# A change to a kernel

A Trainium2 kernel in raw Bass. Each change is traced through the code before it is run; then its result is given, and at the end why.

## The inputs

The reference program's inputs, by name, type and shape:

~~~text
x: float32 [625, 768]
src: int32 [20625]
dst: int32 [20625]
L0_gnn_W: float32 [768, 768]
L0_gnn_b: float32 [768]
L0_mix_W_qkv: float32 [768, 2304]
L0_mix_W_proj: float32 [768, 768]
L0_mix_b_proj: float32 [768]
L0_mix_proj_mat: float32 [266, 64]
L0_ffn_gate_w: float32 [768, 16]
L0_ffn_gate_b: float32 [16]
L0_ffn_fc1_w: float32 [16, 768, 1536]
L0_ffn_fc1_b: float32 [16, 1536]
L0_ffn_ln_w: float32 [16, 1536]
L0_ffn_ln_b: float32 [16, 1536]
L0_ffn_fc2_w: float32 [16, 1536, 768]
L0_ffn_fc2_b: float32 [16, 768]
~~~

## The kernel

This version passes the check below. Parts that the changes do not touch are left out, as marked.

~~~python
import math
from contextlib import ExitStack
import concourse.bass as bass
from concourse import mybir
F32 = mybir.dt.float32
F32R = mybir.dt.float32r
BF16 = mybir.dt.bfloat16
F16 = mybir.dt.float16
I32 = mybir.dt.int32
U32 = mybir.dt.uint32
ALU = mybir.AluOpType
ACT = mybir.ActivationFunctionType
AX = mybir.AxisListType
N, D = 625, 768
TP, NT = 125, 5
C = D // 128
EDGES = 20625
ET = EDGES // TP
BUCKETS = NT * NT
# ... lines 20 to 29 left out
COUNT_BANKS = (BUCKETS + 3) // 4
H, HD, M = 12, 64, 266
# ... lines 32 to 34 left out
MC = 112
# ... lines 36 to 68 left out
def rsqrt(dve, link, y, v, eps, half, tmp):
# ... lines 70 to 72 left out
    for _ in range(3):
# ... lines 74 to 78 left out
        link(dve.scalar_tensor_tensor(out=y, in0=tmp, scalar=1.5, in1=y, op0=ALU.subtract, op1=ALU.mult))
def gps_kernel(nc, x, src, dst, gnn_w, gnn_b, w_qkv, w_proj, b_proj, proj_mat, gate_w, gate_b,
# ... lines 81 to 83 left out
    with ctx:
        base0 = (nc.sbuf_base + 31) // 32 * 32
        def at(name, offset, shape, dt=F32):
            return nc.alloc_sbuf_tensor_at(name, shape, dt, offset=base0 + offset)
# ... lines 88 to 90 left out
        w2hi = at("w2hi", 12 * KB6, [128, FC, D], F32R)
        w2lo = at("w2lo", 18 * KB6, [128, FC, D], F32R)
        w1raw = at("w1raw", 6 * KB6, [128, C, F])
        w2raw = at("w2raw", 18 * KB6, [128, FC, D])
        LOOP = 27 * KB6
        xg = at("xg", LOOP, [128, D])
# ... lines 97 to 101 left out
        ysb = at("ysb", LOOP + 27648, [128, D])
# ... lines 103 to 105 left out
        wraw = {"k": at("wk", 0, [128, C, D]), "v": at("wv", 18432, [128, C, D]),
                "q": at("wq", 150016, [128, C, D]), "h": at("wg", 55296, [128, C, D])}
        wlow = {"k": at("wklo", 0, [128, C, D], F32R), "v": at("wvlo", 18432, [128, C, D], F32R),
                "q": at("wqlo", 150016, [128, C, D], F32R), "h": at("wglo", 55296, [128, C, D], F32R)}
# ... lines 110 to 118 left out
        kvt = at("kvt", 80000, [TAILS, H, HD + 1])
        q1t = at("q1t", 83200, [128, 2, 4, TP])
        q1tt = at("q1tt", 144960, [TAILS, 2, TP])
        aot = at("aot", 73728, [128, C, N])
        xn = at("xn", 162560, [TP, NT, D])
        xhi = at("xhi", 88832, [128, C, N + 1], F32R)
        xlo = at("xlo", 73728, [128, C, N + 1], F32R)
        ao = at("ao", 88832, [TP, NT, D])
        hs = at("hs", 89088, [TP, NT, D])
        xn2 = at("xn2", 73728, [TP, NT, D])
        qt = at("qt", 104192, [128, C, N])
        xn2t = at("xn2t", 104448, [128, 2, C, TP])
        kt = at("kt", 119296, [128, C, N])
        q1 = [at("q1a", 119296, [TP, H, M]), at("q1b", 132128, [TP, H, M])]
        vext = at("vext", 134400, [TP, NT, H, HD + 1])
        adj = at("adj", 132128, [TP, BUCKETS * TP])
        hrow = at("hrow", 168448, [TP, NT, D])
        wp = at("wp", 150016, [128, C, D])
        xs = at("xs", 184320, [TP, NT, D])
        oh = at("oh", 88832, [128, RING, BATCH, TP, 2], BF16)
        ecode = at("ecode", 108832, [128, BATCHES * BATCH, 2], F16)
        offs = at("offs", 109600, [1, ET_TILES], I32)
        etab = at("etab", 145984, [128, ET_TILES, 2])
        eye = at("eye", 147488, [TP, 8 * TP], BF16)
        iota_r = at("iota_r", 149504, [128, TP, 2], F16)
        adjsum = at("adjsum", 104448, [TP, N])
        bias2 = at("bias2", 28864, [TP, 2, D], F32)
        iota_n = at("iota_n", 183808, [128, TP], F16)
        sq = at("sq", 193536, [128, 2, N])
        ehot = at("ehot", 104192, [TP, BUCKETS, ET], BF16)
        erun = at("erun", 150016, [TP, BUCKETS, ET], BF16)
        epos = at("epos", 36864, [TP, BUCKETS, ET])
        bias_f = at("bias_f", 53376, [128, (F + D) // 8])
        bias_s = at("bias_s", 36864, [128, 3, (F + D) // 8], BF16)
# ... lines 153 to 164 left out
        elast = mid("elast", [TP, BUCKETS])
        etot = mid("etot", [TP, BUCKETS], BF16)
        etiles = mid("etiles", [128, BUCKETS])
        eend = mid("eend", [128, BUCKETS])
        efrom = mid("efrom", [128, BUCKETS])
        etcmp = mid("etcmp", [128, 2, BUCKETS])
# ... lines 171 to 234 left out
        dinv = at("dinv", s0 + 2752, [TP, 5, NT])
# ... lines 236 to 273 left out
        T8 = [("c", c) for c in range(C)] + [("l", 0), ("l", 4)]
# ... lines 275 to 312 left out
        groups([("at",) + k for k in T8], R8)
# ... lines 314 to 320 left out
        two("gnn", 0, (0, 1))
        two("gnn", 1, (6, 7))
        two("x2", 0, (3, 4))
        two("gnn", 2, (0, 1))
        groups([("gate", 0)], [5])
        two("x2", 1, (3, 4))
        two("gnn", 3, (6, 7))
        two("x2", 2, (3, 4))
        two("x2", 3, (6, 7))
        two("gnn", 4, (6, 7))
# ... lines 331 to 336 left out
        def fill(pe, key):
            b, n = plan[key]
            if n > 1:
                pe.wait_ge(free[b], n - 1)
            return bank[b]
        def filled(last, key):
            last.then_inc(full[plan[key][0]], 1)
# ... lines 344 to 349 left out
        def sems(names):
            return [sem(n) for n in names.split()]
        ld_x = [sem(f"ld_x{i}") for i in range(NT)]
        ld_idx, ld_bias, ld_proj, ld_gate, ld_ln, ld_wp, ld_eb, ld_gb, ld_table, ld_edges, ld_offs, ld_bf = sems(
            "ld_idx ld_bias ld_proj ld_gate ld_ln ld_wp ld_eb ld_gb ld_table ld_edges ld_offs ld_bf")
        st_x1 = [sem(f"st_x1_{i}") for i in range(NT)]
        st_xn2 = [sem(f"st_xn2_{i}") for i in range(NT)]
        st_padrow, st_pad, st_slot, st_epad, st_offs, st_bias = sems(
            "st_padrow st_pad st_slot st_epad st_offs st_bias")
        st_edges = [sem(f"st_edges{n}") for n in range(IN_FLIGHT)]
        ld_w = {name: sem(f"ld_w_{name}") for name in "hvkq"}
        const_ok, route_const, sel_ok, dve_own, passed = sems("const_ok route_const sel_ok dve_own passed")
        iota_ok, norm_ok, xn_ok, xn_dve, xhi_ok, x_biased, h_scaled = sems("iota_ok norm_ok xn_ok xn_dve xhi_ok x_biased h_scaled")
        iota_r_ok, epad_ok, etot_ok, eslot_ok, eoffs_ok, bias_ok, eye_ok, oh_ready, oh_free, counted, adj_ok, adjsum_ok = sems(
            "iota_r_ok epad_ok etot_ok eslot_ok eoffs_ok bias_ok eye_ok oh_ready oh_free counted adj_ok adjsum_ok")
        half_hi, half_lo, vones_ok, sq_ok, sq_used, kmax_ok, kbias_ok, kexp_ok, k1_ok = sems(
            "half_hi half_lo vones_ok sq_ok sq_used kmax_ok kbias_ok kexp_ok k1_ok")
        qbias_ok, q1_ok, q1t_used, bsplit_zero = sems("qbias_ok q1_ok q1t_used bsplit_zero")
        gate_pad, shared_rows, shared_ok, xt_zero = sems("gate_pad shared_rows shared_ok xt_zero")
        x1_ok, xn2_ok, sc_ok, ex_ok, member_ok, slots_ok, btab_ok = sems(
            "x1_ok xn2_ok sc_ok ex_ok member_ok slots_ok btab_ok")
        ld_w1 = [sem(f"ld_w1_{u}") for u in range(C)]
        ld_w2 = [sem(f"ld_w2_{u}") for u in range(C)]
        w1_hi, w2_hi, w1_lo, w2_lo, w1_lo_pool, w2_lo_pool, w1_used, w2_used = sems(
            "w1_hi w2_hi w1_lo w2_lo w1_lo_pool w2_lo_pool w1_used w2_used")
        gidx_ok, gathered, x_turned, xthi_ok, xtlo_ok = sems("gidx_ok gathered x_turned xthi_ok xtlo_ok")
        fc1_ok, gelu_ok, ln_own, ln_ok, h_turned, v_scaled, hthi_ok, htlo_ok = sems(
            "fc1_ok gelu_ok ln_own ln_ok h_turned v_scaled hthi_ok htlo_ok")
        fc2_ok, y_ok, sidx_ok, scattered = sems("fc2_ok y_ok sidx_ok scattered")
        def done(eng, key):
            b, n = plan[key]
            eng.wait_ge(full[b], n)
        def taken(eng, key):
            b, n = plan[key]
            eng.wait_ge(free[b], n)
        def turn_tokens(pe, name, rows, ready):
            for kind, k in T8:
                ps = fill(pe, (name, kind, k))
                if kind == "c":
                    todo = [(k, i, i) for i in range(4)]
                else:
                    todo = [(c, 4, c - k) for c in range(k, min(C, k + 4))]
                for c, i, place in todo:
                    ready(i)
                    last = pe.transpose(ps[:, place * TP:(place + 1) * TP], rows[:, i, 128 * c:128 * c + 128], ident[0:TP, 0:TP])
                filled(last, (name, kind, k))
        def take_turned(act, name, to):
            for kind, k in T8:
                ps = read(act, (name, kind, k))
                if kind == "c":
                    ins = act.activation(to[:, k, 0:4 * TP], ps[:, 0:4 * TP], ACT.Copy)
                else:
                    n = min(C, k + 4) - k
                    ins = act.activation(to[:, k:k + n, 4 * TP:N],
                                         ps[:, 0:n * TP].rearrange("p (c t) -> p c t", t=TP), ACT.Copy)
                emptied(ins, (name, kind, k))
        def all_turned(eng, name):
            for kind, k in T8:
                taken(eng, (name, kind, k))
# ... lines 409 to 413 left out
        def split_high(act, name, s):
            act.wait_ge(ld_w[name], 16)
            act.activation(high_half(name, s)[:, :, :], wraw[name][:, :, 384 * s:384 * s + 384], ACT.Copy).then_inc(half_hi, 1)
        def split_low(dve, name, s):
            dve.wait_ge(half_hi, HALVES.index((name, s)) + 1)
            dve.tensor_tensor(wlow[name][:, :, 384 * s:384 * s + 384], wraw[name][:, :, 384 * s:384 * s + 384],
                              high_half(name, s)[:, :, :].bitcast(F32), ALU.subtract).then_inc(half_lo, 1)
# ... lines 421 to 424 left out
        def split_hi(act, second, e, units):
            for u in units:
                act.wait_ge((ld_w2 if second else ld_w1)[u], 16 * e + 16)
                act.activation(unit(w2hi if second else w1hi, second, u), unit(w2raw if second else w1raw, second, u),
                               ACT.Copy).then_inc(w2_hi if second else w1_hi, 1)
        def pools(second, u):
            return not second and u == POOL_W1
        def split_lo(eng, second, e, units):
            mine = eng.engine == mybir.EngineType.Pool
            low = (w2_lo_pool if mine else w2_lo) if second else (w1_lo_pool if mine else w1_lo)
            for u in units:
                if pools(second, u) == mine:
                    eng.wait_ge(w2_hi if second else w1_hi, C * e + u + 1)
                    eng.tensor_tensor(unit(w2lo if second else w1lo, second, u), unit(w2raw if second else w1raw, second, u),
                                      unit(w2hi if second else w1hi, second, u).bitcast(F32), ALU.subtract).then_inc(low, 1)
# ... lines 440 to 462 left out
        def _(sp):
# ... lines 464 to 469 left out
            def load_qkv(name, a):
                sp.dma_start(wraw[name][:, :, :], w_qkv.rearrange("(c p) n -> p c n", c=C)[:, :, a:a + D]).then_inc(ld_w[name], 16)
            for m in range(3):
                rows = min(MC, M - MC * m)
                for half in range(2):
                    sp.dma_start(prow[0:rows, m, HD * half:HD * half + HD],
                                 proj_mat[MC * m:MC * m + rows, :]).then_inc(ld_proj, 16)
            for n, of in enumerate((ln_w, ln_b)):
                sp.dma_start(lnrow[:, 2 * n:2 * n + 2, :],
                             of.rearrange("(t e) (c p) -> (e c) t p", t=2, c=FC)).then_inc(ld_ln, 16)
            load_qkv("v", 2 * D)
            load_qkv("k", D)
            sp.wait_ge(epad_ok, 1)
# ... lines 483 to 485 left out
            done(sp, ("xt", "l", 4))
            sp.wait_ge(eslot_ok, 2)
            load_qkv("q", 0)
            sp.wait_ge(eoffs_ok, 1)
            sp.dma_start(region_dram.rearrange("(p w) -> p w", p=128), eoffs[:, :]).then_inc(st_offs, 16)
            sp.wait_ge(bias_ok, 1)
            sp.dma_start(bias1_dram.rearrange("g e (j c) -> (e j) g c", j=8), bias_s[:, :, 0:F // 8]).then_inc(st_bias, 16)
            sp.dma_start(bias2_dram.rearrange("g e (j c) -> (e j) g c", j=8), bias_s[:, :, F // 8:]).then_inc(st_bias, 16)
            done(sp, ("sqq", 0))
# ... lines 495 to 500 left out
            def load(second, e, u):
                if second:
                    sp.dma_start(w2raw[:, 2 * u:2 * u + 2, :], fc2_units[bass.ds(e, 1), :, 2 * u:2 * u + 2, :]
                                 .rearrange("a p c n -> (a p) c n")).then_inc(ld_w2[u], 16)
                else:
                    sp.dma_start(w1raw[:, u, :], fc1_units[bass.ds(e, 1), :, u, :]
                                 .rearrange("a p n -> (a p) n")).then_inc(ld_w1[u], 16)
            done(sp, ("kv", H - 1))
            for u in range(C):
                load(False, 0, u)
            sp.dma_start(bias2[:, 0, :], row(gnn_b).broadcast_to([TP, D])).then_inc(ld_bias, 16)
            sp.dma_start(bias2[:, 1, :], row(b_proj).broadcast_to([TP, D])).then_inc(ld_bias, 16)
            done(sp, ("q1t", 4, H // 2 - 1))
            sp.wait_ge(st_offs, 16)
            sp.dma_start(offs[:, :], row(region_dram)[:, 0:ET_TILES]).then_inc(ld_offs, 16)
            for u in range(3):
                load(True, 0, u)
            sp.dma_start(xn2_dram[N:N + 1, :].rearrange("a (p c) -> (a p) c", p=128), xpad[:, :]).then_inc(st_padrow, 16)
            edges_stored(sp)
            sp.dma_start(etab[:, :, :].bitcast(I32), edge_dram.rearrange("(p w) a -> p w a", p=128)).then_inc(ld_edges, 16)
            sp.wait_ge(st_bias, 32)
            sp.wait_ge(bsplit_zero, 1)
            for g in range(3):
                sp.dma_start(bsplit[32 * g:32 * g + E, 0:F], bias1_dram[g, :, :]).then_inc(ld_eb, 16)
                sp.dma_start(bsplit[32 * g:32 * g + E, F:F + D], bias2_dram[g, :, :]).then_inc(ld_eb, 16)
            done(sp, ("pj", NT - 1, 1))
            sp.dma_start(gatew[:, 0:C * E].rearrange("p (c n) -> p c n", c=C),
                         gate_w.rearrange("(c p) n -> p c n", c=C)).then_inc(ld_gate, 16)
            sp.dma_start(gateb[:, :], row(gate_b).broadcast_to([TP, E])).then_inc(ld_gb, 16)
            sp.wait_ge(route_const, 2)
            sp.dma_start(table_dram.rearrange("(p w) a -> p w a", p=128), padt[:, :, :]).then_inc(st_pad, 16)
            for i in range(NT):
                sp.wait_ge(x1_ok, i + 1)
                sp.dma_start(out[TP * i:TP * i + TP, :], xs[:, i, :]).then_inc(st_x1[i], 16)
                if i == NT - 1:
                    load(True, 0, 3)
                sp.wait_ge(xn2_ok, i + 1)
                sp.dma_start(xn2_dram[TP * i:TP * i + TP, :], xn2[:, i, :]).then_inc(st_xn2[i], 16)
            for u in (4, 5):
                load(True, 0, u)
            sp.wait_ge(st_slot, 16 * TOPK * NT)
            sp.dma_start(table[:, :, :], table_dram.rearrange("(p w) a -> p w a", p=128)).then_inc(ld_table, 16)
            sp.wait_ge(btab_ok, 1)
            nb = sp.value_load(btab[0:1, LAST_OF, TW:TW + 1], min_val=NT + E - 1, max_val=BLOCKS)
            def load_first(j):
                with sp.If(entry(sp, LAST_OF, j, 1)):
                    e = entry(sp, EXPERT, j + 1, E - 1)
                    for u in range(C):
                        sp.wait_ge(w1_used, C * j + u + 1)
                        load(False, e, u)
            def load_second(j):
                with sp.If(entry(sp, NEW_BEFORE, j, 1)):
                    e = entry(sp, EXPERT, j - 1, E - 1)
                    for u in range(C):
                        sp.wait_ge(w2_used, C * j + u + 1)
                        load(True, e, u)
# ... lines 557 to 561 left out
        def _(pool):
            pool.iota(iota_i[:, :], [[1, TP]], base=0, channel_multiplier=0)
            pool.iota(etile_i[:, :], [[1, 2]], base=0, channel_multiplier=2).then_inc(iota_ok, 1)
            pool.memset(epad[:, :, :], -1.0).then_inc(epad_ok, 1)
# ... lines 566 to 573 left out
            pool.memset(xlo[:, :, N:N + 1].bitcast(F32), 0.0).then_inc(const_ok, 1)
            pool.wait_ge(const_ok, 1)
            pool.affine_select(out=ident[:, :], in_=ident[:, :], compare_op=ALU.not_equal, fill=1.0, base=0,
                               pattern=[[-1, 128]], channel_multiplier=1)
            pool.affine_select(out=prefix[:, :], in_=prefix[:, :], compare_op=ALU.is_ge, fill=0.0, base=-1,
                               pattern=[[1, 128]], channel_multiplier=-1)
            pool.affine_select(out=tri[:, :, :], in_=tri[:, :, :], compare_op=ALU.is_ge, fill=0.0, base=-1,
                               pattern=[[1, E], [-1, E]], channel_multiplier=0)
            pool.affine_select(out=diag[:, :], in_=diag[:, :], compare_op=ALU.is_ge, fill=0.0, base=0,
                               pattern=[[-TAIL, H]], channel_multiplier=1)
            pool.memset(sel2[0:64, 10:11], 0.5).then_inc(const_ok, 1)
            pool.wait_ge(const_ok, 2)
            pool.memset(sel2[64:128, 11:12], 0.5).then_inc(const_ok, 1)
            pool.wait_ge(const_ok, 3)
            pool.affine_select(out=diag[:, :], in_=diag[:, :], compare_op=ALU.is_ge, fill=0.0, base=TAIL - 1,
                               pattern=[[TAIL, H]], channel_multiplier=-1).then_inc(const_ok, 1)
            pool.wait_ge(const_ok, 4)
            pool.wait_ge(st_epad, 16)
            for k in range(ET):
                for n, (a, b) in enumerate(HALVES_OF_EDGES):
                    if k == a:
                        pool.wait_ge(eslot_ok, n + 1)
# ... lines 596 to 607 left out
            pool.affine_select(out=sharedf[:, :], in_=sharedf[:, :], compare_op=ALU.is_ge, fill=float(N), base=TP - 1,
# ... lines 609 to 613 left out
            pool.wait_ge(h_scaled, NT)
# ... lines 615 to 617 left out
            for g in range(3):
                pool.wait_ge(sel_ok, g + 1)
                pool.affine_select(out=selw[:, :], in_=selw[:, :], compare_op=ALU.not_equal, fill=1.0, base=-32 * g, pattern=[[-1, E]], channel_multiplier=1).then_inc(sel_ok, 1)
# ... lines 621 to 633 left out
            pool.sem_inc(gidx_ok, NT - 1)
            def gather(b):
                pool.tensor_copy(gidx[:, 0:1], table[:, bass.ds(b, 1), 0]).then_inc(gidx_ok, 1)
                pool.wait_ge(gidx_ok, b)
                pool.sem_inc(passed, 1)
# ... lines 639 to 645 left out
            def scatter(j):
                pool.wait_ge(sidx_ok, j)
                pool.wait_ge(y_ok, j + 1)
                pool.sem_inc(passed, 1)
# ... lines 650 to 705 left out
        def _(dve):
            link = Chain(dve, dve_own)
            def norm(rows, to, p, own):
                width = rows.shape[-1]
                step = 512 if width % 512 == 0 else 384
                parts = width // step
# ... lines 712 to 714 left out
                dve.sem_inc(passed, 1)
# ... lines 716 to 738 left out
            def bucket_totals():
                link(dve.tensor_copy(elast[:, :], erun[:, :, ET - 1]))
                dve.tensor_copy(etot[:, 0:1], elast[:, 0:1])
                dve.tensor_tensor(etot[:, 1:BUCKETS], elast[:, 1:BUCKETS], elast[:, 0:BUCKETS - 1], ALU.subtract).then_inc(etot_ok, 1)
# ... lines 743 to 752 left out
            def slots_of(a, b):
# ... lines 754 to 767 left out
                dve.tensor_copy(eslot[:, a:b], value).then_inc(eslot_ok, 1)
            def tile_regions():
# ... lines 770 to 778 left out
                dve.tensor_copy(eoffs[:, :], at_column).then_inc(eoffs_ok, 1)
            def split_biases():
# ... lines 781 to 785 left out
                dve.tensor_copy(bias_s[:, 2, :], bias_f[:, :]).then_inc(bias_ok, 1)
            def one_hots(n):
                if n >= RING:
                    dve.wait_ge(oh_free, n - RING + 1)
                dve.tensor_tensor(oh[:, n % RING, :, :, :], iota_r[:, :, :].unsqueeze(1).broadcast_to([128, BATCH, TP, 2]),
                                  ecode[:, BATCH * n:BATCH * n + BATCH, :].unsqueeze(2).broadcast_to([128, BATCH, TP, 2]),
                                  ALU.is_equal).then_inc(oh_ready, 1)
# ... lines 793 to 797 left out
            def x_lower(kind, k):
                dve.wait_ge(xhi_ok, T8.index((kind, k)) + 1)
# ... lines 800 to 810 left out
            dve.sem_inc(passed, 1)
# ... lines 812 to 820 left out
            dve.wait_ge(const_ok, 1)
# ... lines 822 to 839 left out
            def square(name, o):
# ... lines 841 to 847 left out
                of = kt if name == "k" else qt
                dve.tensor_tensor(sq[:, n % 2, :], of[:, o, :], of[:, o, :], ALU.mult).then_inc(sq_ok, 1)
# ... lines 850 to 867 left out
            dve.tensor_scalar(nbias[:, 2, :], nbias[:, 0, :], -1.0, kmax[0:TP, 1:2], ALU.mult, ALU.subtract).then_inc(kbias_ok, 1)
# ... lines 869 to 879 left out
            def q_bias(i, p):
# ... lines 881 to 885 left out
                dve.tensor_tensor(nbias[:, 3, n:n + 2], nbias[:, 3, n:n + 2], nbias[:, 1, n:n + 2],
                                  ALU.subtract).then_inc(qbias_ok, 1)
# ... lines 888 to 896 left out
            taken(dve, ("sqq", 0))
            for g in range(2):
                ps = read(dve, ("kvt", g))
                dve.wait_ge(const_ok, 4)
# ... lines 901 to 911 left out
            for i in range(NT):
                for p in range(H // 2):
# ... lines 914 to 917 left out
                    if p % 3 == 2:
# ... lines 919 to 922 left out
                        emptied(dve.tensor_tensor(
                            ao[:, i, 384 * g:384 * g + 384].rearrange("p (h d) -> p h d", h=6), sums[:, :, 0:HD],
                            rden[:, g, :].unsqueeze(2).broadcast_to([TP, 6, HD]), ALU.mult), ("o", i, g))
            all_turned(dve, "at")
            dve.tensor_copy(iota_r[:, :, :], iota_n[:, :].unsqueeze(2).broadcast_to([128, TP, 2])).then_inc(iota_r_ok, 1)
# ... lines 928 to 930 left out
            dve.tensor_copy(eye[:, 4 * TP:5 * TP], ident[0:TP, 0:TP]).then_inc(eye_ok, 1)
# ... lines 932 to 947 left out
            dve.tensor_copy(ecode[:, 0:ET_TILES, :], etab[:, :, :]).then_inc(iota_r_ok, 1)
            dve.wait_ge(iota_r_ok, 2)
# ... lines 950 to 960 left out
            dve.wait_ge(counted, 1)
            for n in range(1, COUNT_BANKS, 2):
                width = min(4, BUCKETS - 4 * n) * TP
                dve.tensor_copy(adj[:, 4 * TP * n:4 * TP * n + width], bank[n][0:TP, 0:width]).then_inc(adj_ok, 1)
            dve.wait_ge(adj_ok, COUNT_BANKS)
            link(dve.tensor_tensor(adjsum[:, :], adj[:, 0:N], adj[:, N:2 * N], ALU.add))
            for b in range(2, NT - 1):
                link(dve.tensor_tensor(adjsum[:, :], adjsum[:, :], adj[:, N * b:N * b + N], ALU.add))
            dve.tensor_tensor(adjsum[:, :], adjsum[:, :], adj[:, N * (NT - 1):], ALU.add).then_inc(adjsum_ok, 1)
            add_projection(4, 0)
            ps = read(dve, ("deg", 0))
            emptied(dve.tensor_copy(dinv[:, 0, :], ps[0:TP, 0:WIDE * NT].rearrange("p (i x) -> p i x", x=WIDE)[:, :, 0]), ("deg", 0))
            taken(dve, ("deg", 0))
            rsqrt(dve, link, dinv[:, 3, :], dinv[:, 0, :], 0.0, dinv[:, 1, :], dinv[:, 2, :])
            for i in range(NT):
                done(dve, ("h", i, 1))
                taken(dve, ("h", i, 0))
                taken(dve, ("h", i, 1))
                dve.tensor_scalar(hs[:, i, :], hrow[:, i, :], dinv[:, 3, i:i + 1], None, ALU.mult).then_inc(h_scaled, 1)
            add_projection(4, 1)
            split_lo(dve, False, 0, (4, 5))
            for s in range(2):
                for i in range(NT):
                    taken(dve, ("pj", i, s))
            def x1_and_norm(i):
                for s in range(2):
                    ps = read(dve, ("gnn", i, s))
                    part = xs[:, i, 384 * s:384 * s + 384]
                    emptied(dve.scalar_tensor_tensor(out=part, in0=ps[0:TP, 0:384], scalar=dinv[:, 3, i:i + 1], in1=part,
                                                     op0=ALU.mult, op1=ALU.add), ("gnn", i, s))
                taken(dve, ("gnn", i, 1))
                dve.sem_inc(x1_ok, 1)
                norm(xs[:, i, :], xn2[:, i, :], TP, link).then_inc(xn2_ok, 1)
            def x_low_shared():
                dve.wait_ge(xthi_ok, 1)
                dve.wait_ge(xt_zero, 1)
                dve.tensor_tensor(xtlo[:, :, 0:TP], xn2t[:, 0, :, :], xthi[:, :, 0:TP].bitcast(F32), ALU.subtract).then_inc(xtlo_ok, 1)
            def x_low(b):
                dve.wait_ge(xthi_ok, b + 1)
                dve.tensor_tensor(xtlo[:, 0:4, :].rearrange("p c t -> p (c t)"), tr_ps[0][:, :],
                                  xthi[:, 0:4, :].rearrange("p c t -> p (c t)").bitcast(F32), ALU.subtract)
                dve.tensor_tensor(xtlo[:, 4:6, :].rearrange("p c t -> p (c t)"), tr_ps[1][:, 0:256],
                                  xthi[:, 4:6, :].rearrange("p c t -> p (c t)").bitcast(F32), ALU.subtract).then_inc(xtlo_ok, 1)
            STEPS = 11
            def hidden_low(j, hi=hthi, lo=htlo):
                dve.wait_ge(hthi_ok, j)
                dve.tensor_tensor(lo[:, :, :].rearrange("p c t -> p (c t)"), hid[:, :],
                                  hi[:, :, :].rearrange("p c t -> p (c t)").bitcast(F32), ALU.subtract).then_inc(htlo_ok, 1)
# ... lines 1009 to 1016 left out
            def scores():
                for g in range(2):
                    taken(dve, ("gate", g))
                link(dve.memset(sc[:, :, 0:1], NEG))
                link(dve.tensor_reduce(mx[:, :], sc[:, :, :], AX.X, ALU.max))
                dve.tensor_tensor(sc[:, :, :], sc[:, :, :], mx[:, :].unsqueeze(2).broadcast_to([TP, NT, E]),
                                  ALU.subtract).then_inc(sc_ok, 1)
# ... lines 1024 to 1042 left out
            def take_places():
# ... lines 1044 to 1047 left out
                taken(dve, ("cnt", 0))
                taken(dve, ("pos", 0))
# ... lines 1050 to 1134 left out
        def _(act):
            act.wait_ge(const_ok, 1)
# ... lines 1137 to 1145 left out
            for n, (kind, k) in enumerate(T8):
                ps = read(act, ("xt", kind, k))
                if kind == "c":
                    act.activation(xhi[:, k, 0:4 * TP], ps[:, 0:4 * TP], ACT.Copy).then_inc(xhi_ok, 1)
                else:
                    m = min(C, k + 4) - k
                    act.activation(xhi[:, k:k + m, 4 * TP:N], ps[:, 0:m * TP].rearrange("p (c t) -> p c t", t=TP),
                                   ACT.Copy).then_inc(xhi_ok, 1)
# ... lines 1154 to 1188 left out
            def copy_keys(i):
                for h in range(H):
                    ps = read(act, ("ddk", i, h))
                    emptied(act.activation(kfeat[:, i, h, :], ps[0:TP, 0:M], ACT.Copy), ("ddk", i, h))
# ... lines 1193 to 1201 left out
            for i in range(NT):
                taken(act, ("ddk", i, H - 1))
# ... lines 1204 to 1219 left out
            def take_pair(i, p):
# ... lines 1221 to 1224 left out
                emptied(act.activation(q1t[:, n % 2, :, :], ps[:, 0:4 * TP].rearrange("p (m t) -> p m t", m=4), ACT.Copy),
                        ("q1t", i, p))
            def take_tail(i):
                ps = read(act, ("tail", i))
                if i >= 2:
                    done(act, ("o", i - 2, 1))
                emptied(act.activation(q1tt[:, i % 2, :], ps[0:TAILS, 0:TP], ACT.Copy), ("tail", i))
            for p in range(H // 2):
                q_exp(0, p)
            done(act, ("kv", H - 1))
            for i in range(NT):
                take_pair(i, 0)
                if i >= 1:
                    done(act, ("tail", i - 1))
                    for p in range(H // 2):
                        done(act, ("q1t", i - 1, p))
# ... lines 1241 to 1248 left out
            split_hi(act, False, 0, range(C - 2))
            act.wait_ge(x_biased, NT + 1)
            split_hi(act, False, 0, range(C - 2, C))
            act.wait_ge(counted, 1)
            for n in range(0, COUNT_BANKS, 2):
                width = min(4, BUCKETS - 4 * n) * TP
                act.activation(adj[:, 4 * TP * n:4 * TP * n + width], bank[n][0:TP, 0:width], ACT.Copy).then_inc(adj_ok, 1)
            def take_xn2(i):
                for s, n in ((0, 4), (1, 2)):
                    ps = read(act, ("x2", i, s))
                    emptied(act.activation(xn2t[:, i % 2, 4 * s:4 * s + n, :],
                                           ps[:, 0:n * TP].rearrange("p (c t) -> p c t", t=TP), ACT.Copy), ("x2", i, s))
            def x_high_shared():
                act.wait_ge(xt_zero, 1)
                for s in range(2):
                    taken(act, ("x2", 0, s))
                act.activation(xthi[:, :, 0:TP], xn2t[:, 0, :, :], ACT.Copy).then_inc(xthi_ok, 1)
# ... lines 1266 to 1270 left out
            def hidden_scale(j, e):
                act.wait_ge(h_turned, j)
                for c in range(FC):
                    last = act.activation(hid[:, 128 * c:128 * c + 128], tr_ps[c // 4][:, 128 * (c % 4):128 * (c % 4) + 128],
                                          ACT.Identity, scale=lnw[:, bass.ds(e, 1), c], bias=lnb[:, bass.ds(e, 1), c])
                last.then_inc(v_scaled, 1)
            def hidden_high(j, hi=hthi):
                act.wait_ge(v_scaled, j)
                act.activation(hi[:, :, :].rearrange("p c t -> p (c t)"), hid[:, :], ACT.Copy).then_inc(hthi_ok, 1)
# ... lines 1280 to 1283 left out
            def x_high(b):
                act.wait_ge(x_turned, b)
                act.activation(xthi[:, 0:4, :].rearrange("p c t -> p (c t)"), tr_ps[0][:, :], ACT.Copy)
                act.activation(xthi[:, 4:6, :].rearrange("p c t -> p (c t)"), tr_ps[1][:, 0:256], ACT.Copy).then_inc(xthi_ok, 1)
            def weigh(j):
                act.wait_ge(fc2_ok, j)
                act.wait_ge(sidx_ok, j)
                act.activation(ysb[:, 0:384], y_ps[0][:, 0:384], ACT.Copy, scale=sidx[:, 1:2].bitcast(F32))
                act.activation(ysb[:, 384:768], y_ps[1][:, 0:384], ACT.Copy, scale=sidx[:, 1:2].bitcast(F32)).then_inc(y_ok, 1)
            act.sem_inc(y_ok, 1)
# ... lines 1294 to 1296 left out
            done(act, ("gnn", NT - 1, 1))
# ... lines 1298 to 1306 left out
            done(act, ("gate", 1))
# ... lines 1308 to 1355 left out
        def _(pe):
            pe.wait_ge(const_ok, 3)
            for n in range(WARM):
                pe.transpose(bank[0][:, 0:128], ident[:, :], ident[:, :])
            turn_tokens(pe, "xt", xn, lambda i: pe.wait_ge(xn_dve, (i + 1) // 2) if i % 2 else pe.wait_ge(xn_ok, i // 2 + 1))
# ... lines 1361 to 1367 left out
            for m in range(3):
                rows = min(MC, M - MC * m)
# ... lines 1370 to 1384 left out
            def bucket_ranks():
                pe.wait_ge(etot_ok, 1)
# ... lines 1387 to 1430 left out
            taken(pe, ("pt", 0))
# ... lines 1432 to 1434 left out
            for o in range(C):
                columns_times("q", o, ("q", o - 1) if o else ("k", C - 1))
                if o == 0:
                    ps = fill(pe, ("kmx", 0))
                    pe.wait_ge(kmax_ok, 1)
                    filled(pe.matmul(ps[0:TP, 0:TP], kmax[0:TP, 0:1].broadcast_to([TP, TP]), ident[0:TP, 0:TP],
                                     start=True, stop=True), ("kmx", 0))
            pe.wait_ge(vones_ok, 1)
            for s in range(2):
                taken(pe, ("v", NT - 1, s))
            for g in range(2):
                ps = fill(pe, ("kvt", g))
# ... lines 1447 to 1451 left out
                filled(last, ("kvt", g))
# ... lines 1453 to 1455 left out
                for h in range(6 * g, 6 * g + 6):
                    ps = fill(pe, ("kv", h))
# ... lines 1458 to 1461 left out
                    filled(last, ("kv", h))
# ... lines 1463 to 1465 left out
            def turn_pair(i, p):
                ps = fill(pe, ("q1t", i, p))
# ... lines 1468 to 1470 left out
                filled(last, ("q1t", i, p))
            def attend(i, p):
                g = p // 3
                ps = fill(pe, ("o", i, g)) if p % 3 == 0 else bank[plan[("o", i, g)][0]]
                taken(pe, ("q1t", i, p))
# ... lines 1476 to 1481 left out
                if p % 3 == 2:
                    taken(pe, ("tail", i))
                    filled(pe.matmul(ps[0:TP, 0:6 * (HD + 1)], q1tt[:, i % 2, :], kvt[:, 6 * g:6 * g + 6, :], start=False, stop=True), ("o", i, g))
            for g in range(2):
                taken(pe, ("kvt", g))
            for h in range(H):
                taken(pe, ("kv", h))
            for i in range(NT):
                pe.wait_ge(q1_ok, 2 * i + 1)
                turn_pair(i, 0)
                for p in range(H // 2):
# ... lines 1493 to 1496 left out
                    if p == 2:
                        ps = fill(pe, ("tail", i))
                        filled(pe.transpose(ps[0:TAILS, 0:TP], q1tail[:, i % 2, :, :].rearrange("p h m -> p (h m)"),
                                            ident[0:TP, 0:TP]), ("tail", i))
                    for r in AHEAD[p] if i + 1 < NT else ():
                        project("ddq", qt, i + 1, 2 * r)
                        project("ddq", qt, i + 1, 2 * r + 1)
                    attend(i, p)
            for i in range(NT):
                for g in range(2):
                    taken(pe, ("o", i, g))
            pe.wait_ge(const_ok, 3)
            turn_tokens(pe, "at", ao, lambda i: None)
            all_turned(pe, "at")
            pe.wait_ge(ld_wp, 16)
            def counts_begin():
                pe.wait_ge(ld_offs, 16)
                pe.wait_ge(eye_ok, 1)
                taken(pe, ("pj", 1, 1))
                for n in range(COUNT_BANKS):
                    width = min(4, BUCKETS - 4 * n) * TP
                    own = [j for j in range(4) if (4 * n + j) % (NT + 1) == 0 and 4 * n + j < BUCKETS]
# ... lines 1519 to 1522 left out
            def count(a, b):
                for t in range(a, b):
# ... lines 1525 to 1528 left out
                    pe.wait_ge(oh_ready, t // BATCH + 1)
# ... lines 1530 to 1532 left out
                    if t % BATCH == BATCH - 1:
                        last.then_inc(oh_free, 1)
                if b == ET_TILES:
                    last_count = pe.matmul(bank[COUNT_BANKS - 1][0:TP, 0:TP], eye[:, 4 * TP:5 * TP], eye[:, 0:TP], start=False, stop=True,
                                           skip_group_check=True)
                    last_count.then_inc(counted, 1)
            def project_out(n):
                i, s = n // 2, n % 2
                if n == FIRST_BESIDE:
                    counts_begin()
                ps = fill(pe, ("pj", i, s))
                for c in range(C):
                    last = pe.matmul(ps[0:TP, 0:384], aot[:, c, TP * i:TP * i + TP], wp[:, c, 384 * s:384 * s + 384],
                                     start=c == 0, stop=c == C - 1)
                    if c == C - 1:
                        filled(last, ("pj", i, s))
                    if FIRST_BESIDE <= n < LAST_BESIDE and c % 2:
                        count(beside(n, c // 2), beside(n, c // 2 + 1))
            for n in range(2 * NT - 1):
                project_out(n)
            pe.wait_ge(adjsum_ok, 1)
            ps = fill(pe, ("deg", 0))
            for o in range(NT):
                last = pe.matmul(ps[0:TP, WIDE * o:WIDE * o + WIDE], adjsum[:, TP * o:TP * o + TP], ones[0:TP, :],
                                 start=True, stop=True)
            filled(last, ("deg", 0))
            project_out(2 * NT - 1)
            def messages(i):
                for s in range(2):
                    ps = fill(pe, ("gnn", i, s))
                    for b in range(NT):
                        pe.wait_ge(h_scaled, b + 1)
                        last = pe.matmul(ps[0:TP, 0:384], adj[:, TP * (NT * b + i):TP * (NT * b + i) + TP], hs[:, b, 384 * s:384 * s + 384],
                                         start=b == 0, stop=b == NT - 1)
                    filled(last, ("gnn", i, s))
            def turn_xn2(i):
                for s, n in ((0, 4), (1, 2)):
                    ps = fill(pe, ("x2", i, s))
                    pe.wait_ge(xn2_ok, i + 1)
                    for c in range(n):
                        last = pe.transpose(ps[:, c * TP:c * TP + TP], xn2[:, i, 128 * (4 * s + c):128 * (4 * s + c) + 128], ident[0:TP, 0:TP])
                    filled(last, ("x2", i, s))
            def gate(i):
                g, place = (0, i) if i < GATES_TOGETHER else (1, i - GATES_TOGETHER)
                ps = fill(pe, ("gate", g)) if place == 0 else bank[plan[("gate", g)][0]]
                for s in range(2):
                    taken(pe, ("x2", i, s))
# ... lines 1580 to 1582 left out
                if i in (GATES_TOGETHER - 1, NT - 1):
                    filled(last, ("gate", g))
# ... lines 1585 to 1608 left out
            def fc1(j, e, beside={}):
                pe.wait_ge(xtlo_ok, j + 1)
                for c in range(C):
# ... lines 1612 to 1614 left out
                    for k, (a, w) in enumerate(((xthi, w1hi), (xthi, w1lo), (xtlo, w1hi))):
# ... lines 1616 to 1621 left out
            def fc2(j, e, high=hthi, low=htlo, beside={}):
                pe.wait_ge(htlo_ok, j)
                for c in range(FC):
# ... lines 1625 to 1628 left out
                    for k, (a, w) in enumerate(((high, w2hi), (high, w2lo), (low, w2hi))):
# ... lines 1630 to 1635 left out
                bias(y_ps[1][:, 0:384], e, F + 384, F + D).then_inc(fc2_ok, 1)
            pe.sem_inc(w2_used, 2 * C)
            def places():
                pe.wait_ge(member_ok, 1)
                pe.wait_ge(y_ok, 2)
                ps = fill(pe, ("cnt", 0))
# ... lines 1642 to 1713 left out
~~~

## The check

Each version is built for the chip and then run in the instruction-level simulator with its race detector on. The run must end, and the outputs must be finite and agree with the reference within bounds. A version can fail by a data race, a semaphore race, a deadlock, NaN or inf, wrong values, a read of memory that it has not written, or a refusal by the build. The simulator fills memory that was never written with NaN and refuses most reads of bytes that still belong to an earlier tile. The race detector takes semaphore waits and drains, with what follows from them, as order. Queue order serves between TensorE's matmuls and transposes, except in the row-tile case below; on another engine it does not order a compute instruction's write after an earlier compute instruction's read, whatever the distance. It also counts as data races, when nothing orders them, two engines on one PSUM bank and 32-partition quadrant, reads included; two matmuls from different row tiles of one tiling mode into one bank and quadrant; and two Pool instructions in which different Q7 cores both read or both write the same 16 partitions, the cores being counted from each operand's start partition. A wait on an engine's compute instruction covers its earlier compute instructions. Most reads of SBUF or PSUM bytes last written under another tensor's name are refused, padding included.

## Change 1, to the kernel above

~~~diff
--- before.py
+++ after.py
@@ -124,7 +124,7 @@
         xhi = at("xhi", 88832, [128, C, N + 1], F32R)
         xlo = at("xlo", 73728, [128, C, N + 1], F32R)
         ao = at("ao", 88832, [TP, NT, D])
-        hs = at("hs", 89088, [TP, NT, D])
+        hs = at("hs", 89088, [TP, NT, D], F32R)
         xn2 = at("xn2", 73728, [TP, NT, D])
         qt = at("qt", 104192, [128, C, N])
         xn2t = at("xn2t", 104448, [128, 2, C, TP])
@@ -132,7 +132,10 @@
         q1 = [at("q1a", 119296, [TP, H, M]), at("q1b", 132128, [TP, H, M])]
         vext = at("vext", 134400, [TP, NT, H, HD + 1])
         adj = at("adj", 132128, [TP, BUCKETS * TP])
+        adjlo = at("adjlo", 132128, [TP, BUCKETS * TP], F32R)
+        adjhi = at("adjhi", 116736, [TP, BUCKETS * TP], F32R)
         hrow = at("hrow", 168448, [TP, NT, D])
+        hslo = at("hslo", 168448, [TP, NT, D], F32R)
         wp = at("wp", 150016, [128, C, D])
         xs = at("xs", 184320, [TP, NT, D])
         oh = at("oh", 88832, [128, RING, BATCH, TP, 2], BF16)
@@ -360,8 +363,8 @@
         ld_w = {name: sem(f"ld_w_{name}") for name in "hvkq"}
         const_ok, route_const, sel_ok, dve_own, passed = sems("const_ok route_const sel_ok dve_own passed")
         iota_ok, norm_ok, xn_ok, xn_dve, xhi_ok, x_biased, h_scaled = sems("iota_ok norm_ok xn_ok xn_dve xhi_ok x_biased h_scaled")
-        iota_r_ok, epad_ok, etot_ok, eslot_ok, eoffs_ok, bias_ok, eye_ok, oh_ready, oh_free, counted, adj_ok, adjsum_ok = sems(
-            "iota_r_ok epad_ok etot_ok eslot_ok eoffs_ok bias_ok eye_ok oh_ready oh_free counted adj_ok adjsum_ok")
+        iota_r_ok, epad_ok, etot_ok, eslot_ok, eoffs_ok, bias_ok, eye_ok, oh_ready, oh_free, counted, adj_ok, adjsum_ok, adj_high, adj_low, h_high = sems(
+            "iota_r_ok epad_ok etot_ok eslot_ok eoffs_ok bias_ok eye_ok oh_ready oh_free counted adj_ok adjsum_ok adj_high adj_low h_high")
         half_hi, half_lo, vones_ok, sq_ok, sq_used, kmax_ok, kbias_ok, kexp_ok, k1_ok = sems(
             "half_hi half_lo vones_ok sq_ok sq_used kmax_ok kbias_ok kexp_ok k1_ok")
         qbias_ok, q1_ok, q1t_used, bsplit_zero = sems("qbias_ok q1_ok q1t_used bsplit_zero")
@@ -513,8 +516,7 @@
             done(sp, ("q1t", 4, H // 2 - 1))
             sp.wait_ge(st_offs, 16)
             sp.dma_start(offs[:, :], row(region_dram)[:, 0:ET_TILES]).then_inc(ld_offs, 16)
-            for u in range(3):
-                load(True, 0, u)
+            load(True, 0, 0)
             sp.dma_start(xn2_dram[N:N + 1, :].rearrange("a (p c) -> (a p) c", p=128), xpad[:, :]).then_inc(st_padrow, 16)
             edges_stored(sp)
             sp.dma_start(etab[:, :, :].bitcast(I32), edge_dram.rearrange("(p w) a -> p w a", p=128)).then_inc(ld_edges, 16)
@@ -533,7 +535,8 @@
                 sp.wait_ge(x1_ok, i + 1)
                 sp.dma_start(out[TP * i:TP * i + TP, :], xs[:, i, :]).then_inc(st_x1[i], 16)
                 if i == NT - 1:
-                    load(True, 0, 3)
+                    for u in (1, 2, 3):
+                        load(True, 0, u)
                 sp.wait_ge(xn2_ok, i + 1)
                 sp.dma_start(xn2_dram[TP * i:TP * i + TP, :], xn2[:, i, :]).then_inc(st_xn2[i], 16)
             for u in (4, 5):
@@ -968,16 +971,24 @@
                 link(dve.tensor_tensor(adjsum[:, :], adjsum[:, :], adj[:, N * b:N * b + N], ALU.add))
             dve.tensor_tensor(adjsum[:, :], adjsum[:, :], adj[:, N * (NT - 1):], ALU.add).then_inc(adjsum_ok, 1)
             add_projection(4, 0)
+            def adj_block(of, i):
+                return of[:, :].rearrange("p (b i x) -> p b i x", b=NT, i=NT)[:, :, i, :]
+            def adj_lower(i):
+                dve.wait_ge(adj_high, i + 1)
+                dve.tensor_tensor(adj_block(adjlo, i), adj_block(adj, i), adj_block(adjhi, i).bitcast(F32), ALU.subtract).then_inc(adj_low, 1)
+            adj_lower(0)
             ps = read(dve, ("deg", 0))
             emptied(dve.tensor_copy(dinv[:, 0, :], ps[0:TP, 0:WIDE * NT].rearrange("p (i x) -> p i x", x=WIDE)[:, :, 0]), ("deg", 0))
             taken(dve, ("deg", 0))
             rsqrt(dve, link, dinv[:, 3, :], dinv[:, 0, :], 0.0, dinv[:, 1, :], dinv[:, 2, :])
-            for i in range(NT):
-                done(dve, ("h", i, 1))
-                taken(dve, ("h", i, 0))
-                taken(dve, ("h", i, 1))
-                dve.tensor_scalar(hs[:, i, :], hrow[:, i, :], dinv[:, 3, i:i + 1], None, ALU.mult).then_inc(h_scaled, 1)
+            dve.sem_inc(h_high, 1)
+            for i in range(NT):
+                dve.wait_ge(h_high, i + 2)
+                dve.scalar_tensor_tensor(out=hslo[:, i, :], in0=hrow[:, i, :], scalar=dinv[:, 3, i:i + 1], in1=hs[:, i, :].bitcast(F32),
+                                         op0=ALU.mult, op1=ALU.subtract).then_inc(h_scaled, 1)
             add_projection(4, 1)
+            for i in range(1, NT):
+                adj_lower(i)
             split_lo(dve, False, 0, (4, 5))
             for s in range(2):
                 for i in range(NT):
@@ -1253,6 +1264,16 @@
             for n in range(0, COUNT_BANKS, 2):
                 width = min(4, BUCKETS - 4 * n) * TP
                 act.activation(adj[:, 4 * TP * n:4 * TP * n + width], bank[n][0:TP, 0:width], ACT.Copy).then_inc(adj_ok, 1)
+            act.wait_ge(adj_ok, COUNT_BANKS)
+            for i in range(NT):
+                act.activation(adjhi[:, :].rearrange("p (b i x) -> p b i x", b=NT, i=NT)[:, :, i, :],
+                               adj[:, :].rearrange("p (b i x) -> p b i x", b=NT, i=NT)[:, :, i, :], ACT.Copy).then_inc(adj_high, 1)
+            act.wait_ge(h_high, 1)
+            for i in range(NT):
+                done(act, ("h", i, 1))
+                taken(act, ("h", i, 0))
+                taken(act, ("h", i, 1))
+                act.activation(hs[:, i, :], hrow[:, i, :], ACT.Copy, scale=dinv[:, 3, i:i + 1]).then_inc(h_high, 1)
             def take_xn2(i):
                 for s, n in ((0, 4), (1, 2)):
                     ps = read(act, ("x2", i, s))
@@ -1558,13 +1579,17 @@
             filled(last, ("deg", 0))
             project_out(2 * NT - 1)
             def messages(i):
-                for s in range(2):
-                    ps = fill(pe, ("gnn", i, s))
-                    for b in range(NT):
-                        pe.wait_ge(h_scaled, b + 1)
-                        last = pe.matmul(ps[0:TP, 0:384], adj[:, TP * (NT * b + i):TP * (NT * b + i) + TP], hs[:, b, 384 * s:384 * s + 384],
-                                         start=b == 0, stop=b == NT - 1)
-                    filled(last, ("gnn", i, s))
+                pe.wait_ge(adj_low, i + 1)
+                parts = [fill(pe, ("gnn", i, s)) for s in range(2)]
+                for b in range(NT):
+                    pe.wait_ge(h_scaled, b + 1)
+                    block_of = slice(TP * (NT * b + i), TP * (NT * b + i) + TP)
+                    for k, (a, rows) in enumerate(((adjhi, hs), (adjhi, hslo), (adjlo, hs))):
+                        for s in range(2):
+                            last = pe.matmul(parts[s][0:TP, 0:384], a[:, block_of], rows[:, b, 384 * s:384 * s + 384],
+                                             start=b == 0 and k == 0, stop=b == NT - 1 and k == 2)
+                            if b == NT - 1 and k == 2:
+                                filled(last, ("gnn", i, s))
             def turn_xn2(i):
                 for s, n in ((0, 4), (1, 2)):
                     ps = fill(pe, ("x2", i, s))
~~~

### Trace

**Step 1. The diff in order.**
- `hs` becomes F32R. New tensors are `adjlo` (same address as `adj`), `adjhi` (116736) and `hslo` (same address as `hrow`).
- New semaphores are `adj_high`, `adj_low` and `h_high`.
- SP now loads w2raw unit 0 early, and units 1 to 3 at `i == NT - 1`.
- DVE gains `adj_block`, `adj_lower` and `dve.sem_inc(h_high, 1)`. The `tensor_scalar` into `hs` becomes a `scalar_tensor_tensor` into `hslo`.
- ACT gains five `adjhi` copies and five scaled copies of `hrow` into `hs`.
- PE `messages` now issues three products per block into two PSUM parts held open together.

**Step 2. Does `adjhi` collide with anything?**
`w2raw` begins at 18*KB6. A unit is 2*768*4 = 6144 bytes, and six units fill the 6*KB6 between `w2hi` and `w2lo`, so KB6 = 6144. Unit 0 covers 110592..116736, unit 1 ends at 122880, unit 2 at 129024 and unit 3 at 135168. `adjhi` covers 116736..129236, that is units 1, 2 and the start of 3.

Those loads now follow `sp.wait_ge(x1_ok, i + 1)` with i = 4, and that increment follows `taken(dve, ("gnn", 4, 1))`, so PE's last `adjhi` matmul is complete. Earlier users `q1a`, `kt` and `qt` were read by PE before `counted`, for which ACT waits. This placement closes.

**Step 3. `adj_ok` and `adj_high`.**
COUNT_BANKS = 7: ACT gives 4 increments and DVE gives 3. ACT waits for all 7 before reading `adj`, so its reads follow DVE's copies. `adj_high` rises from 1 to 5 from ACT alone, and `adj_lower(i)` waits for i+1. ACT's read of block i therefore ends before `adjlo` overwrites that block. The ACT side closes.

**Step 4. Is DVE's own read of `adj` finished before `adj_lower(0)` writes there?**
The last read is `dve.tensor_tensor(adjsum, adjsum, adj[:, N * (NT - 1):], ALU.add).then_inc(adjsum_ok, 1)`, covering columns 2500..3124. It has no `link`. `adj_lower(0)` writes i = 0 of each b: columns 0..124, 625..749, and so on to 2500..2624. The last range overlaps that read.

The waits between them are those of `add_projection(4, 0)`, whose body is left out, and `adj_high` >= 1. `adj_high` comes from ACT, which waited for `adj_ok` and not for `adjsum_ok`. The PE result for `("pj", 4, 0)` is `project_out(8)`, issued before `pe.wait_ge(adjsum_ok, 1)`, so it gives no order either.

The check says queue order on DVE does not order a write after an earlier read. Unless the unseen body has its own wait on DVE, this is a data race.

**Step 5. `h_high` and `hs`.**
`rsqrt` ends in `link(...)`. Elsewhere, as in `link(memset)` followed by a dependent reduce, `link` must wait at once, so `dinv` is complete before `sem_inc(h_high, 1)`. ACT's wait for 1 can be met only by that increment.

ACT's increments then give 2 to 6, and DVE waits 2, 3, 4, 5, 6. No semaphore race appears. `hs` at 89088..104448 overlaps `oh`, whose PE reads end before `counted`, and ACT has waited for it.

Row i of `hrow` is read by ACT, then by DVE as `hslo` row i replaces it. Both reads see the `hrow` name, and the in-place write is elementwise.

**Step 6. How long do the bytes of `hrow` now have to stay alive?**
Before, they were dead once `h_scaled` reached 5. Now `hslo` (168448..183808) is read by PE throughout `messages(0)` to `messages(4)`. The printed waiter on `h_scaled` outside PE is Pool: `pool.wait_ge(h_scaled, NT)`, followed by lines left out.

LOOP = 27*6144 = 165888. `xg` is [128, 768] fp32 and covers 165888..168960, already overlapping `hslo` row 0. `ysb` starts at LOOP + 27648 = 193536. The 24576 bytes between fit `xthi`, `xtlo` (3072 each) and three 6144-byte tensors such as `hid`, `hthi` and `htlo`. These loop buffers cover `hslo` whole.

`x_high_shared` and `x_low_shared` wait `xt_zero` and write only columns 0:TP, so another engine zeroes columns 125..127 beforehand. The Pool wait on `h_scaled` fits a guard for that memset over `hrow`. The exact lines 615 to 617 are not printed.

**Step 7. Schedule around that Pool wait.**
PE reads `hslo[:, 0]` after `h_scaled` 1, `hslo[:, 1]` after 2, and for `messages(1)` onward reads all five rows again. Pool is released at `h_scaled` = 5 with no wait on any gnn result. A Pool write in 168960..175104 would be unordered with those PE reads. Later PE reads would also meet bytes written under another name.

The first meeting would be Pool's write against PE's `messages(0)` reads of rows 0 to 2, a data race. `h_scaled` no longer marks the end of use of this region, and the diff changes nothing in Pool.

**Step 8. `messages` and the banks.**
`fill` of both parts for i = 4 takes banks 6 and 7, after `x2` 3 in the plan. For i = 0 they are banks 0 and 1. The consumers of earlier uses do not need this message, so no cycle forms. `start` is true once per bank (b = 0, k = 0), and `stop` at b = 4, k = 2. One group per bank matches the Trainium skill's PSUM page on `first_mm` clearing a whole bank's bits.

`adj_low` 1 comes early. `adj_low` 2 to 5 come after `add_projection(4, 1)`, which needs only `project_out(9)`, earlier in PE's queue. No deadlock.

**Step 9. Operands.**
All F32R tensors are written by ACT Copy or by a DVE subtract, as in the weight splits. The moving width of 384 is even. The scale is a [125, 1] fp32 pointer. Three-product splitting keeps precision. Nothing illegal appears.

**Step 10. Weighing.**
Two places point to the same class. One is `adjlo` over `adj` against the unlinked `adjsum` read, resting on printed lines apart from the helper's body. The other is `hslo` left in a region Pool reclaims after `h_scaled`. The `adjsum` pair comes first in time. A stale-name read is the next alternative, but the unordered access is met before it. The forecast is a data race.

Verdict before the run: it fails with a data race (chance of passing: 8 in 100).

### Result

The version failed with a data race.

~~~text
RaceCondition: Single-core race (core 0)
WRITE(adjlo_100) without proper synchronization with prior op READ(adj_99) which is DVE instruction #407, but this WRITE is only synchronized with DVE instructions through #406.
Prior Instruction I-2434 : DVE TensorTensor wait:S[dve_own]>=101 out=[dt.float32@adjsum_112_set:[[625, 125], [1, 625]]] in=[dt.float32@adjsum_112_set:[[625, 125], [1, 625]], dt.float32@adj_99_set+2500:[[3125, 125], [1, 625]]] op=AluOpType.add  update:S[adjsum_ok]++1
Current Instruction I-2439 : DVE TensorTensor wait:S[adj_high]>=1 out=[dt.float32r@adjlo_100_set:[[3125, 125], [625, 5], [1, 125]]] in=[dt.float32@adj_99_set:[[3125, 125], [625, 5], [1, 125]], dt.float32@adjhi_101_set:[[3125, 125], [625, 5], [1, 125]]] op=AluOpType.subtract  update:S[adj_low]++1
~~~

## Trying a fix

Step 4 found it: #407, I-2434, reads `adj_99`; I-2439 writes `adjlo_100`, ordered only through #406. Likely `adj` holds small integer counts, exact in F32R, so `adjlo` is zero. Dropping it ends the write and frees bytes for `hslo`, curing steps 6 and 7 too.

~~~diff
--- before.py
+++ after.py
@@ -133,8 +133,7 @@
         vext = at("vext", 134400, [TP, NT, H, HD + 1])
         adj = at("adj", 132128, [TP, BUCKETS * TP])
-        adjlo = at("adjlo", 132128, [TP, BUCKETS * TP], F32R)
         adjhi = at("adjhi", 116736, [TP, BUCKETS * TP], F32R)
         hrow = at("hrow", 168448, [TP, NT, D])
-        hslo = at("hslo", 168448, [TP, NT, D], F32R)
+        hslo = at("hslo", 129280, [TP, NT, D], F32R)
         wp = at("wp", 150016, [128, C, D])
         xs = at("xs", 184320, [TP, NT, D])
@@ -364,6 +363,6 @@
         const_ok, route_const, sel_ok, dve_own, passed = sems("const_ok route_const sel_ok dve_own passed")
         iota_ok, norm_ok, xn_ok, xn_dve, xhi_ok, x_biased, h_scaled = sems("iota_ok norm_ok xn_ok xn_dve xhi_ok x_biased h_scaled")
-        iota_r_ok, epad_ok, etot_ok, eslot_ok, eoffs_ok, bias_ok, eye_ok, oh_ready, oh_free, counted, adj_ok, adjsum_ok, adj_high, adj_low, h_high = sems(
-            "iota_r_ok epad_ok etot_ok eslot_ok eoffs_ok bias_ok eye_ok oh_ready oh_free counted adj_ok adjsum_ok adj_high adj_low h_high")
+        iota_r_ok, epad_ok, etot_ok, eslot_ok, eoffs_ok, bias_ok, eye_ok, oh_ready, oh_free, counted, adj_ok, adjsum_ok, adj_high, h_high = sems(
+            "iota_r_ok epad_ok etot_ok eslot_ok eoffs_ok bias_ok eye_ok oh_ready oh_free counted adj_ok adjsum_ok adj_high h_high")
         half_hi, half_lo, vones_ok, sq_ok, sq_used, kmax_ok, kbias_ok, kexp_ok, k1_ok = sems(
             "half_hi half_lo vones_ok sq_ok sq_used kmax_ok kbias_ok kexp_ok k1_ok")
@@ -972,10 +971,4 @@
             dve.tensor_tensor(adjsum[:, :], adjsum[:, :], adj[:, N * (NT - 1):], ALU.add).then_inc(adjsum_ok, 1)
             add_projection(4, 0)
-            def adj_block(of, i):
-                return of[:, :].rearrange("p (b i x) -> p b i x", b=NT, i=NT)[:, :, i, :]
-            def adj_lower(i):
-                dve.wait_ge(adj_high, i + 1)
-                dve.tensor_tensor(adj_block(adjlo, i), adj_block(adj, i), adj_block(adjhi, i).bitcast(F32), ALU.subtract).then_inc(adj_low, 1)
-            adj_lower(0)
             ps = read(dve, ("deg", 0))
             emptied(dve.tensor_copy(dinv[:, 0, :], ps[0:TP, 0:WIDE * NT].rearrange("p (i x) -> p i x", x=WIDE)[:, :, 0]), ("deg", 0))
@@ -988,6 +981,4 @@
                                          op0=ALU.mult, op1=ALU.subtract).then_inc(h_scaled, 1)
             add_projection(4, 1)
-            for i in range(1, NT):
-                adj_lower(i)
             split_lo(dve, False, 0, (4, 5))
             for s in range(2):
@@ -1580,14 +1571,14 @@
             project_out(2 * NT - 1)
             def messages(i):
-                pe.wait_ge(adj_low, i + 1)
+                pe.wait_ge(adj_high, i + 1)
                 parts = [fill(pe, ("gnn", i, s)) for s in range(2)]
                 for b in range(NT):
                     pe.wait_ge(h_scaled, b + 1)
                     block_of = slice(TP * (NT * b + i), TP * (NT * b + i) + TP)
-                    for k, (a, rows) in enumerate(((adjhi, hs), (adjhi, hslo), (adjlo, hs))):
+                    for k, (a, rows) in enumerate(((adjhi, hs), (adjhi, hslo))):
                         for s in range(2):
                             last = pe.matmul(parts[s][0:TP, 0:384], a[:, block_of], rows[:, b, 384 * s:384 * s + 384],
-                                             start=b == 0 and k == 0, stop=b == NT - 1 and k == 2)
-                            if b == NT - 1 and k == 2:
+                                             start=b == 0 and k == 0, stop=b == NT - 1 and k == 1)
+                            if b == NT - 1 and k == 1:
                                 filled(last, ("gnn", i, s))
             def turn_xn2(i):
~~~

No `adjlo` write remains. `hslo` covers 129280..144640, past `adjhi` (ends 129236) and before `etab`. Its writes follow `("deg", 0)`, hence `adjsum_ok`, and ACT's `adj` reads through `h_high`. Units 3 to 5 of `w2raw` load after the last message. `h_scaled` again ends the use of `hrow`, so Pool's guard holds. The risks are an unseen live tensor in 129280..144640, another order gap on ACT, and non-integer counts; a pass is more likely than not. Chance of passing: 76 in 100.

The patched version passed the check.

The run confirms that the patch cures the reported race without an added wait; the patched version was not run on a chip. It gives up the third product. That `adj` holds small integer counts, and that Pool guards `hrow`, are guesses at left-out lines. Agreement within bounds fits a negligible low part. Moving `hslo` was not tested alone, so "curing steps 6 and 7 too" is not proven.

## Why change 1 failed

The check's rule decides: queue order on an engine other than TensorE does not order a compute instruction's write after an earlier compute instruction's read. Before the change the unlinked sum was harmless, because no DVE instruction wrote over `adj` before DVE's wait for `("deg", 0)`, which PE fills after its wait for `adjsum_ok`. Whether a chip would be harmed stays open: the Trainium skill calls VectorE strict FIFO, and the stale data it measures there come from a read after a write.

The trace in hindsight. The forecast was right, and step 4 decided it. Its condition on the unseen body of `add_projection` is settled by the message: nothing there covered the last sum.

Steps 6 and 7 rest on left-out lines: the loop buffers between `xg` and `ysb` and the Pool lines after `pool.wait_ge(h_scaled, NT)` are not printed, so the Pool write over `hslo` in step 7 is a guess that no run reached. The patched version lacks that risk, since `hslo` no longer lies over `hrow`, and ACT and DVE finish reading `hrow` before `h_scaled` reaches 5.

The patched version keeps `adjhi` where step 2 placed it and holds two banks open as in step 8, with two products in place of three. Its pass agrees with both findings.

To carry over. When a change adds a write over bytes that earlier instructions read, a result over its own input under a second name included, list every earlier reader of those bytes, those on the writing engine included, and check that the waits or drains ahead of the write cover each of them and not only the producers.
